# Vector-engine schedule of the input transforms for the second convolution, moved to a table of gaps

A Trainium2 kernel in raw Bass, reviewed for correctness before it was run.

## The reference

~~~python
import numpy as np
import jax
import jax.numpy as jnp
def _softmax(x, axis=-1):
    return jax.nn.softmax(x, axis=axis)
def _gelu(x):
    return jax.nn.gelu(x, approximate=True)
def _silu(x):
    return jax.nn.silu(x)
def _sigmoid(x):
    return jax.nn.sigmoid(x)
def _layernorm(x, axis=-1, eps=1e-05):
    m = jnp.mean(x, axis=axis, keepdims=True)
    v = jnp.var(x, axis=axis, keepdims=True)
    return (x - m) / jnp.sqrt(v + eps)
def _scatter_add(tgt, idx, src, axis=0):
    return tgt.at[idx].add(src)
def _segment_sum(src, seg, n):
    return jax.ops.segment_sum(src, seg, n)
kernel_name = 'mk_conv_seq_d2_conv_nchw128_r2_b4e403'
def setup_inputs(seed: int=0):
    np.random.seed(seed)
    _w = jnp.asarray
    def _rec_inputs():
        import jax
        import jax.numpy as jnp
        _gk = jax.random.key(seed)
        x = -0.000125 + 0.9999 * jax.random.normal(jax.random.fold_in(_gk, 1), (16, 64, 64, 64), jnp.float32)
        return x
    x = _rec_inputs()
    def _L0_conv_setup():
        import jax, jax.numpy as jnp
        import numpy as np
        from jax import lax
        H_STEP = 1.0 / 3.0
        N_STEPS = 3
        def _conv(x, w):
            return lax.conv_general_dilated(x, w, window_strides=(1, 1), padding='SAME', dimension_numbers=('NCHW', 'OIHW', 'NCHW'))
        key = jax.random.key(seed)
        ks = jax.random.split(key, 5)
        B, C, H, W = (16, 64, 64, 64)
        fan_in = C * 9
        return {'x': jax.random.normal(ks[0], (B, C, H, W), dtype=jnp.float32), 'w1': jax.random.normal(ks[1], (C, C, 3, 3), dtype=jnp.float32) * (2.0 / fan_in) ** 0.5, 'b1': jax.random.normal(ks[2], (C,), dtype=jnp.float32) * 0.01, 'w2': jax.random.normal(ks[3], (C, C, 3, 3), dtype=jnp.float32) * (2.0 / fan_in) ** 0.5, 'b2': jax.random.normal(ks[4], (C,), dtype=jnp.float32) * 0.01}
    _L0_conv_all = _L0_conv_setup()
    _L0_conv_in = {k: v for k, v in _L0_conv_all.items() if k in ('w1', 'b1', 'w2', 'b2')}
    del _L0_conv_all
    def _L1_conv_setup():
        import jax, jax.numpy as jnp
        import numpy as np
        MIDC = 64
        HEADS = 8
        HEADC = MIDC // HEADS
        EPS = 1e-05
        def _ln(t, w, b):
            m = t.mean(-1, keepdims=True)
            s = jnp.std(t, axis=-1, ddof=1, keepdims=True)
            return w * ((t - m) / (s + EPS)) + b
        key = jax.random.key(seed)
        ks = jax.random.split(key, 8)
        B, C, H, W = (8, MIDC, 128, 128)
        s = 1.0 / np.sqrt(C)
        x = jax.random.normal(ks[0], (B, C, H, W), dtype=jnp.float32)
        qkv_w = jax.random.normal(ks[1], (3 * C, C), dtype=jnp.float32) * s
        o1_w = jax.random.normal(ks[2], (C, C), dtype=jnp.float32) * s
        o2_w = jax.random.normal(ks[3], (C, C), dtype=jnp.float32) * s
        kln_w = 1.0 + 0.1 * jax.random.normal(ks[4], (HEADS, 1, HEADC), dtype=jnp.float32)
        kln_b = 0.1 * jax.random.normal(ks[5], (HEADS, 1, HEADC), dtype=jnp.float32)
        vln_w = 1.0 + 0.1 * jax.random.normal(ks[6], (HEADS, 1, HEADC), dtype=jnp.float32)
        vln_b = 0.1 * jax.random.normal(ks[7], (HEADS, 1, HEADC), dtype=jnp.float32)
        return {'x': x, 'qkv_w': qkv_w, 'o1_w': o1_w, 'o2_w': o2_w, 'kln_w': kln_w, 'kln_b': kln_b, 'vln_w': vln_w, 'vln_b': vln_b}
    _L1_conv_all = _L1_conv_setup()
    _L1_conv_in = {k: v for k, v in _L1_conv_all.items() if k in ('qkv_w', 'o1_w', 'o2_w', 'kln_w', 'kln_b', 'vln_w', 'vln_b')}
    del _L1_conv_all
    return {'x': x, 'L0_conv_w1': _L0_conv_in['w1'], 'L0_conv_b1': _L0_conv_in['b1'], 'L0_conv_w2': _L0_conv_in['w2'], 'L0_conv_b2': _L0_conv_in['b2'], 'L1_conv_qkv_w': _L1_conv_in['qkv_w'], 'L1_conv_o1_w': _L1_conv_in['o1_w'], 'L1_conv_o2_w': _L1_conv_in['o2_w'], 'L1_conv_kln_w': _L1_conv_in['kln_w'], 'L1_conv_kln_b': _L1_conv_in['kln_b'], 'L1_conv_vln_w': _L1_conv_in['vln_w'], 'L1_conv_vln_b': _L1_conv_in['vln_b']}
def reference(x, L0_conv_w1, L0_conv_b1, L0_conv_w2, L0_conv_b2, L1_conv_qkv_w, L1_conv_o1_w, L1_conv_o2_w, L1_conv_kln_w, L1_conv_kln_b, L1_conv_vln_w, L1_conv_vln_b):
    import jax
    import jax.numpy as jnp
    def _L0_conv_ref(x, w1, b1, w2, b2):
        import jax, jax.numpy as jnp
        import numpy as np
        from jax import lax
        H_STEP = 1.0 / 3.0
        N_STEPS = 3
        def _conv(x, w):
            return lax.conv_general_dilated(x, w, window_strides=(1, 1), padding='SAME', dimension_numbers=('NCHW', 'OIHW', 'NCHW'))
        for _ in range(N_STEPS):
            t = jax.nn.relu(_conv(x, w1) + b1[None, :, None, None])
            x = x + H_STEP * (_conv(t, w2) + b2[None, :, None, None])
        return jax.nn.relu(x)
    def _L1_conv_ref(x, qkv_w, o1_w, o2_w, kln_w, kln_b, vln_w, vln_b):
        import jax, jax.numpy as jnp
        import numpy as np
        MIDC = 64
        HEADS = 8
        HEADC = MIDC // HEADS
        EPS = 1e-05
        def _ln(t, w, b):
            m = t.mean(-1, keepdims=True)
            s = jnp.std(t, axis=-1, ddof=1, keepdims=True)
            return w * ((t - m) / (s + EPS)) + b
        B, C, H, W = x.shape
        hc = C // HEADS
        N = H * W
        qkv = jnp.einsum('oc,bchw->bhwo', qkv_w, x)
        qkv = qkv.reshape(B, N, HEADS, 3 * hc).transpose(0, 2, 1, 3)
        q, k, v = jnp.split(qkv, 3, axis=-1)
        k = _ln(k, kln_w, kln_b)
        v = _ln(v, vln_w, vln_b)
        kv = jnp.einsum('bhnd,bhne->bhde', k, v) / N
        o = jnp.einsum('bhnd,bhde->bhne', q, kv)
        o = o.transpose(0, 2, 1, 3).reshape(B, H, W, C).transpose(0, 3, 1, 2)
        ret = o + x
        u = jnp.einsum('oc,bchw->bohw', o1_w, ret)
        u = jax.nn.gelu(u, approximate=False)
        u = jnp.einsum('oc,bchw->bohw', o2_w, u) + x
        return jax.nn.gelu(u, approximate=False)
    def _gn(v, G=32, eps=1e-05):
        B_, C_, H_, W_ = v.shape
        g = v.reshape(B_, G, C_ // G, H_, W_)
        m = jnp.mean(g, axis=(2, 3, 4), keepdims=True)
        s = jnp.var(g, axis=(2, 3, 4), keepdims=True)
        return ((g - m) / jnp.sqrt(s + eps)).reshape(v.shape)
    def _ln_c(v, eps=1e-06):
        m = jnp.mean(v, axis=1, keepdims=True)
        s = jnp.var(v, axis=1, keepdims=True)
        return (v - m) / jnp.sqrt(s + eps)
    def _ln_t(v, eps=1e-05):
        m = jnp.mean(v, axis=-1, keepdims=True)
        s = jnp.var(v, axis=-1, keepdims=True)
        return (v - m) / jnp.sqrt(s + eps)
    def _to_tokens(v):
        B_, C_, H_, W_ = v.shape
        return v.reshape(B_, C_, H_ * W_).transpose(0, 2, 1)
    def _from_tokens(t, like):
        B_, C_, H_, W_ = like.shape
        return t.transpose(0, 2, 1).reshape(B_, C_, H_, W_)
    x = _L0_conv_ref(x, L0_conv_w1, L0_conv_b1, L0_conv_w2, L0_conv_b2)
    x = _L1_conv_ref(x, L1_conv_qkv_w, L1_conv_o1_w, L1_conv_o2_w, L1_conv_kln_w, L1_conv_kln_b, L1_conv_vln_w, L1_conv_vln_b)
    return x
_drawn_inputs = setup_inputs
def setup_inputs(seed=0):
    import zlib
    import numpy as np
    out = dict(_drawn_inputs(seed))
    spreads = {}
    factors = {'L0_conv_b1': 8.0, 'L0_conv_b2': 8.0}
    for name, (base, spread) in spreads.items():
        noise = np.random.default_rng([zlib.crc32(name.encode()), seed]).standard_normal(out[name].shape)
        drawn = base * np.exp(spread * noise) if base else spread * noise
        out[name] = jnp.asarray(drawn.astype(out[name].dtype))
    for name, factor in factors.items():
        out[name] = (out[name] * factor).astype(out[name].dtype)
    return out
~~~

## The kernel before

This version deadlocked:

~~~text
DeadlockException: Deadlock detected!
simulate(): machine quiescent with 41 timeline(s) still parked — deadlock:
  core 0 I-128: parked on SemWait { wait: SyncWait { sync_type: semaphore, id: 150, ant_name: Some("y_ready"), wait_mode: sem_ge_imm, wait_value: Some(4), wait_reg: None }, receive_overhead_ns: 0 }
  core 0 I-2337: parked on SemWait { wait: SyncWait { sync_type: semaphore, id: 113, ant_name: Some("conv_ready"), wait_mode: sem_ge_imm, wait_value: Some(71), wait_reg: None }, receive_overhead_ns: 11 }
  core 0 I-360: parked on SemWait { wait: SyncWait { sync_type: semaphore, id: 119, ant_name: Some("dx_made"), wait_mode: sem_ge_imm, wait_value: Some(13), wait_reg: None }, receive_overhead_ns: 8 }
  core 0 I-6207: parked on DeviceAcquire { device: Engine { engine: PE, component: WAIT_STAGE }, role: OTHER, parts: DeviceParts { mask: 65535, mode: 0 } }
  core 0 I-6207: parked on SemWait { wait: SyncWait { sync_type: semaphore, id: 114, ant_name: Some("drained"), wait_mode: sem_ge_imm, wait_value: Some(69), wait_reg: None }, receive_overhead_ns: 29 }
  core 0 I-6208: parked on DeviceAcquire { device: Engine { engine: PE, component: WAIT_STAGE }, role: OTHER, parts: DeviceParts { mask: 65535, mode: 0 } }
  core 0 I-6209: parked on DeviceAcquire { device: Engine { engine: PE, component: WAIT_STAGE }, role: OTHER, parts: DeviceParts { mask: 65535, mode: 0 } }
[cut]
~~~

~~~python
import concourse.bass as bass
from concourse import mybir
from contextlib import ExitStack
F32 = mybir.dt.float32
ALU = mybir.AluOpType
ACT = mybir.ActivationFunctionType
AX = mybir.AxisListType
IMAGES, CH, ROWS, COLS = 16, 64, 64, 64
P = 2 * CH
PAIRS = IMAGES // 2
PADDED = COLS + 2
WIDE = 2 * PADDED
STEPS = 3
H_STEP = 1.0 / 3.0
K = 3
BANK = 512
BOTH = 2 * BANK
HEADS, HD = 8, 8
LN_EPS = 1e-5
ONE = CH + 1
X_RING, V_RING = 3, 3
BLOCKS, HALVES, PARTS = 4, 2, 3
SLOTS = 36
TILES = 4
SPAN = TILES * COLS
PLANES = (1, 2, 3, 4, 0, 5)
CHUNK_ROWS = 8
CHUNKS = ROWS // 2 // CHUNK_ROWS
CONV0, CONV1 = "conv0", "conv1"
def phases(it):
    new, old = it, it - 1
    both = [(CONV0, new, 0), (CONV1, old, 1), (CONV1, new, 0), (CONV0, old, 2), (CONV0, new, 1), (CONV1, old, 2)]
    return [p if 0 <= p[1] < PAIRS else None for p in both]
ITERATIONS = PAIRS + 2
GAPS = []
for _it in range(ITERATIONS):
    _gap = 0
    for _nth, _phase in enumerate(phases(_it)):
        if _nth in (0, 3, 4):
            for _b in range(BLOCKS):
                GAPS += [(_it, _gap + 2 * _b + _sub, _phase and (*_phase, _b), _sub) for _sub in range(2)]
            _gap += 2 * BLOCKS
        else:
            GAPS += [(_it, _gap + _u, _phase and (*_phase, _u), 1) for _u in range(HALVES * PARTS)]
            _gap += HALVES * PARTS
UNITS = [unit for _it, _gap, unit, sub in GAPS if unit and sub == 1]
NUMBER = {unit: n for n, unit in enumerate(UNITS)}
CONV0S = [u[:3] for u in UNITS if u[0] == CONV0 and u[3] == 0]
CONV1S = [u[:3] for u in UNITS if u[0] == CONV1 and u[3] == 0]
assert [u[1:] for u in CONV0S] == [u[1:] for u in CONV1S]
FIRST = {u[1:]: n for n, u in enumerate(CONV0S)}
PIXELS, PROJECT, DEVIATION, INVERT, NORMALISE, OUTER, FOLD, UP, DOWN, FINISH, RELU = (
    "pixels", "project", "deviation", "invert", "normalise", "outer", "fold", "up", "down", "finish", "relu")
def steps(kind, *numbers):
    return [(kind, k) for k in numbers]
LATE = {
    1: steps(PIXELS, 0), 2: steps(PROJECT, 0) + steps(PIXELS, 1), 3: steps(PROJECT, 1), 4: steps(PROJECT, 2) + steps(PIXELS, 2),
    5: steps(PROJECT, 3), 6: steps(PIXELS, 3), 7: steps(DEVIATION, 0), 8: steps(INVERT, 0), 9: steps(NORMALISE, 0, 1),
    10: steps(NORMALISE, 2, 3) + steps(OUTER, 0), 11: steps(OUTER, 1, 2), 12: steps(OUTER, 3) + steps(PROJECT, 4),
    14: steps(PROJECT, 5), 15: steps(RELU, 0), 16: steps(PROJECT, 6), 17: steps(RELU, 1), 18: steps(PROJECT, 7),
    19: steps(DEVIATION, 1),
    20: steps(INVERT, 1), 21: steps(NORMALISE, 4, 5), 22: steps(NORMALISE, 6, 7) + steps(OUTER, 4),
    23: steps(OUTER, 5, 6), 24: steps(OUTER, 7), 25: steps(FOLD, 0), 26: steps(FOLD, 1), 27: steps(FOLD, 2),
    28: steps(FOLD, 3) + steps(UP, 0), 29: steps(DOWN, 0) + steps(FINISH, 0),
    30: steps(UP, 1), 31: steps(DOWN, 1) + steps(FINISH, 1), 32: steps(UP, 2), 33: steps(DOWN, 2) + steps(FINISH, 2),
    34: steps(UP, 3), 35: steps(DOWN, 3) + steps(FINISH, 3),
}
LAST = {
    13: (steps(PIXELS, 0) + steps(PROJECT, 0) + steps(PIXELS, 1) + steps(PROJECT, 1) + steps(PIXELS, 2)
         + steps(PROJECT, 2, 3) + steps(PIXELS, 3) + steps(DEVIATION, 0) + steps(INVERT, 0)),
    20: steps(NORMALISE, 0, 1) + steps(OUTER, 0, 1), 21: steps(NORMALISE, 2, 3) + steps(OUTER, 2, 3),
    22: steps(PROJECT, 4) + steps(RELU, 0), 23: steps(PROJECT, 5) + steps(RELU, 1), 24: steps(PROJECT, 6),
    25: steps(PROJECT, 7) + steps(DEVIATION, 1),
    26: steps(INVERT, 1) + steps(NORMALISE, 4, 5) + steps(OUTER, 4),
    27: steps(NORMALISE, 6, 7) + steps(OUTER, 5, 6, 7) + steps(FOLD, 0, 1, 2, 3) + steps(UP, 0),
    36: steps(DOWN, 0) + steps(FINISH, 0), 37: steps(UP, 1), 38: steps(DOWN, 1) + steps(FINISH, 1),
    39: steps(UP, 2), 40: steps(DOWN, 2) + steps(FINISH, 2), 41: steps(UP, 3) + steps(DOWN, 3) + steps(FINISH, 3),
}
def todo(it, gap):
    table = LAST if it == PAIRS else LATE
    return table.get(gap, []) if 0 <= it - 2 < PAIRS else []
RING = [(it - 2, *s) for it, gap, _unit, _sub in GAPS for s in todo(it, gap) if s[0] in (PROJECT, UP, DOWN)]
PROJECTED = (0, 1, 6, 7, 2, 3, 4, 5)
def conv_attention_kernel(nc, x, w1, b1, w2, b2, qkv_w, o1_w, o2_w, kln_w, kln_b, vln_w, vln_b, out):
    ctx = ExitStack()
    with ctx:
        def sb(name, shape):
            return ctx.enter_context(nc.sbuf_tensor(name, shape, F32))
        def sem(name):
            return ctx.enter_context(nc.semaphore(name))
        xs = [sb(f"xs{k}", [P, ROWS + 2, PADDED]) for k in range(X_RING)]
        t = sb("t", [P, SLOTS, 2, PADDED])
        v = [sb(f"v{k}", [P, TILES, 6, 2, PADDED]) for k in range(V_RING)]
        q = sb("q", [P, 4 * TILES, WIDE])
        eo = sb("eo", [P, TILES, 2, WIDE])
        m = sb("m", [P, 4, BANK])
        m_ends = [sb(f"m_ends{k}", [P, 2, BANK]) for k in range(2)]
        sums = sb("sums", [P, 4, BANK])
        dx = [sb(f"dx{h}", [P, 2, 4 * TILES, PADDED]) for h in range(HALVES)]
        kv = sb("kv", [P, 4, 2, 4, 2, ONE])
        rstd = [sb(f"rstd{h}", [P, 4, 2 * BANK // HD]) for h in range(2)]
        g = [sb(f"g{k}", [P, 2, BANK]) for k in range(2)]
        squares = g
        y = [sb(f"y{k}", [P, BOTH]) for k in range(2)]
        w1_t = sb("w1_t", [P, K * K, CH])
        fw = sb("fw", [P, 6, K, CH])
        kvw = sb("kvw", [P, P])
        gw = sb("gw", [P, CH])
        o2 = sb("o2", [P, CH])
        b1_col = sb("b1_col", [P, 1])
        b2_col = sb("b2_col", [P, 1])
        b2_third = sb("b2_third", [P, 1])
        ident = sb("ident", [P, P])
        head_mask = sb("head_mask", [CH, HEADS, HD])
        k_affine = sb("k_affine", [ONE, CH])
        v_affine = sb("v_affine", [ONE, CH])
        ln_cols = sb("ln_cols", [CH, 2])
        q_w = sb("q_w", [ONE, CH])
        o1_t = sb("o1_t", [CH, CH])
        outer_sb = sb("outer_sb", [ONE, 2, ONE])
        half_affine = outer_sb[:, :, 0:CH]
        kv_head = sb("kv_head", [ONE, 2, CH])
        mix = sb("mix", [CH, 2, CH])
        w_raw = [q[0:CH, :, :].rearrange("p r w -> p (r w)")[:, 0:2 * CH * K * K],
                 v[2][0:CH, 0:2, :, :, :].rearrange("p s k i w -> p (s k i w)")[:, 0:2 * CH * K * K]]
        kv_rows = y[0][:, 0:P]
        o_rows = y[0][0:CH, P:2 * P]
        o1_rows = y[0][0:CH, 2 * P:2 * P + CH]
        pixels = y
        kvw_sum = y[1][:, 0:P // HD]
        kvw_mean = y[1][:, 64:64 + P // HD]
        g_first = m[:, 0, 0:K * CH]
        g_total = m[:, 1, 0:K * CH]
        ps = ctx.enter_context(nc.psum_tensor("ps", [P, 8 * BANK], F32))
        conv_ps = [ps[:, BOTH * k:BOTH * (k + 1)] for k in range(2)]
        ring_ps = ps[:, 2 * BOTH:3 * BOTH]
        small_ps = ps[:, 3 * BOTH:4 * BOTH].rearrange("p (i c) -> p i c", i=2)
        outer_ps = small_ps[0:ONE, :, 0:ONE]
        half_ps = small_ps[0:ONE, :, 128:128 + CH]
        head_ps = small_ps[0:CH, :, 192:192 + CH]
        mix_ps = small_ps[0:CH, :, 256:256 + CH]
        gw_ps = small_ps[:, 0, 320:320 + CH]
        w1_ps = ps[:, 0:K * K * CH]
        w2_ps = ring_ps[:, 0:K * K * CH]
        rest_ps = small_ps[:, 1, :]
        w_in = [sem(f"w_in{k}") for k in range(2)]
        biases_in = sem("biases_in")
        rest_in = sem("rest_in")
        zeroed = sem("zeroed")
        ident_made = sem("ident_made")
        pads_made = sem("pads_made")
        mask_made = sem("mask_made")
        transposed = sem("transposed")
        w1_copied = sem("w1_copied")
        rest_made = sem("rest_made")
        setup_step = sem("setup_step")
        weights_made = sem("weights_made")
        conv_ready = sem("conv_ready")
        drained = sem("drained")
        t_read = sem("t_read")
        v_made = sem("v_made")
        sums_made = sem("sums_made")
        ends_made = sem("ends_made")
        dx_made = sem("dx_made")
        x_added = [sem(f"x_added{h}") for h in range(HALVES)]
        x_loaded = [[sem(f"x_loaded{k}_{c}") for c in range(CHUNKS)] for k in range(X_RING)]
        pixels_made = sem("pixels_made")
        relu_done = sem("relu_done")
        proj_ready = sem("proj_ready")
        proj_taken = sem("proj_taken")
        squares_summed = sem("squares_summed")
        std_ready = sem("std_ready")
        std_eps = sem("std_eps")
        rstd_ready = sem("rstd_ready")
        normalised = sem("normalised")
        outer_read = sem("outer_read")
        small_ready = sem("small_ready")
        small_taken = sem("small_taken")
        up_ready = sem("up_ready")
        gelu_done = sem("gelu_done")
        down_ready = sem("down_ready")
        down_added = sem("down_added")
        y_ready = sem("y_ready")
        stored = [sem(f"stored{k}") for k in range(2)]
        REST_DMAS = 1 + 2 * 3 + 1 + 4
        def two_halves(tile, h):
            rows = tile[:, 1:ROWS + 1, 1:COLS + 1].rearrange("p (g r) w -> p g r w", g=4)
            return rows[:, 0:4:3] if h == 0 else rows[:, 1:3]
        block = ctx.enter_context(nc.Block())
        @block.sync
        def _(sp):
            def load_chunk(a, c):
                at = CHUNK_ROWS * c
                for p in range(2):
                    for r in (at, ROWS - CHUNK_ROWS - at):
                        sp.dma_start(xs[a % X_RING][CH * p:CH * p + CH, 1 + r:1 + r + CHUNK_ROWS, 1:COLS + 1],
                                     x[2 * a + p][:, r:r + CHUNK_ROWS, :]).then_inc(x_loaded[a % X_RING][c], 16)
            for c in range(2):
                load_chunk(0, c)
            for p in range(2):
                sp.dma_start(b1_col[CH * p:CH * p + CH, :], b1.rearrange("(c a) -> c a", a=1)).then_inc(biases_in, 16)
                sp.dma_start(b2_col[CH * p:CH * p + CH, :], b2.rearrange("(c a) -> c a", a=1)).then_inc(biases_in, 16)
            for copy in range(2):
                sp.dma_start(w_raw[1][:, CH * K * K * copy:CH * K * K * (copy + 1)],
                             w2.rearrange("o c y x -> o (c y x)")).then_inc(w_in[1], 16)
            for c in range(2, CHUNKS):
                load_chunk(0, c)
            qkv_v = qkv_w.rearrange("(h t d) c -> t h d c", h=HEADS, t=3)
            sp.dma_start(q_w[0:CH, :], qkv_v[0]).then_inc(rest_in, 16)
            for copy in range(2):
                columns = slice(CH * copy, CH * copy + CH)
                sp.dma_start(kv_rows[0:CH, columns], qkv_v[1]).then_inc(rest_in, 16)
                sp.dma_start(kv_rows[CH:P, columns], qkv_v[2]).then_inc(rest_in, 16)
                sp.dma_start(o_rows[:, columns], o2_w).then_inc(rest_in, 16)
            sp.dma_start(o1_rows, o1_w).then_inc(rest_in, 16)
            for k, (w, b, mat) in enumerate(((kln_w, kln_b, k_affine), (vln_w, vln_b, v_affine))):
                sp.dma_start(ln_cols[:, k:k + 1], w.rearrange("h a d -> (h d) a")).then_inc(rest_in, 16)
                sp.dma_start(mat[CH:ONE, :], b.rearrange("h a d -> a (h d)")).then_inc(rest_in, 16)
            for a in range(1, X_RING):
                for c in range(CHUNKS):
                    load_chunk(a, c)
            for a in range(PAIRS):
                for k in range(4):
                    use = 4 * a + k
                    sp.wait_ge(y_ready, use + 1)
                    for p in range(2):
                        sp.dma_start(out[2 * a + p][:, 16 * k:16 * k + 16, :],
                                     y[use % 2][CH * p:CH * p + CH, :].rearrange("p (j w) -> p j w", w=COLS)
                                     ).then_inc(stored[use % 2], 16)
                if a + X_RING < PAIRS:
                    sp.wait_ge(down_added, 4 * a + 4)
                    for c in range(CHUNKS):
                        load_chunk(a + X_RING, c)
            for k in range(2):
                sp.wait_ge(stored[k], 32 * PAIRS * 4 // 2)
        @block.gpsimd
        def _(pool):
            nc.gpsimd.memset(ident[:, :], 0.0).then_inc(zeroed, 1)
            pool.wait_ge(zeroed, 1)
            nc.gpsimd.affine_select(out=ident[:, :], in_=ident[:, :], compare_op=ALU.not_equal, fill=1.0,
                                    base=0, pattern=[[-1, P]], channel_multiplier=1).then_inc(ident_made, 1)
            for tile in xs:
                nc.gpsimd.memset(tile[:, 0:ROWS + 2:ROWS + 1, :], 0.0)
                nc.gpsimd.memset(tile[:, 1:ROWS + 1, 0:PADDED:PADDED - 1], 0.0).then_inc(pads_made, 1)
            nc.gpsimd.memset(t[:, 0:SLOTS, :, :], 0.0).then_inc(pads_made, 1)
            for h in range(HALVES):
                nc.gpsimd.memset(dx[h][:, :, :, 0:PADDED:PADDED - 1], 0.0).then_inc(pads_made, 1)
            nc.gpsimd.memset(kv[:, :, :, :, :, CH:ONE], 1.0).then_inc(pads_made, 1)
            nc.gpsimd.memset(head_mask[:, :, :], 1.0 / (ROWS * COLS)).then_inc(zeroed, 1)
            pool.wait_ge(zeroed, 2)
            nc.gpsimd.affine_select(out=head_mask[:, :, :], in_=head_mask[:, :, :], compare_op=ALU.is_ge, fill=0.0,
                                    base=0, pattern=[[-HD, HEADS], [0, HD]], channel_multiplier=1).then_inc(zeroed, 1)
            pool.wait_ge(zeroed, 3)
            nc.gpsimd.affine_select(out=head_mask[:, :, :], in_=head_mask[:, :, :], compare_op=ALU.is_ge, fill=0.0,
                                    base=HD - 1, pattern=[[HD, HEADS], [0, HD]], channel_multiplier=-1
                                    ).then_inc(mask_made, 1)
            for n, (_conv, a, _s) in enumerate(CONV1S):
                for h in range(HALVES):
                    pool.wait_ge(dx_made, HALVES * n + h + 1)
                    tile = xs[a % X_RING].rearrange("p r w -> p (r w)")
                    for side, row in enumerate((1 + 16 * h, 49 - 16 * h)):
                        nc.gpsimd.dma_start(tile[:, row * PADDED:(row + 16) * PADDED],
                                            dx[h][:, side, :, :].rearrange("p r w -> p (r w)"),
                                            accum_op=ALU.add).then_inc(x_added[h], 16)
        @block.scalar
        def _(act):
            for copy in range(2):
                act.dma_start(w_raw[0][:, CH * K * K * copy:CH * K * K * (copy + 1)],
                              w1.rearrange("o c y x -> o (c y x)")).then_inc(w_in[0], 16)
            act.wait_ge(transposed, 1)
            nc.scalar.activation(w1_t.rearrange("p y o -> p (y o)"), w1_ps, ACT.Copy).then_inc(w1_copied, 1)
            act.wait_ge(biases_in, 16 * 4)
            act.wait_ge(pads_made, X_RING + 1)
            def drain_conv0(unit):
                n = NUMBER[unit]
                b, first = unit[3], FIRST[unit[1:3]]
                act.wait_ge(conv_ready, n + 1)
                if first:
                    act.wait_ge(t_read, 4 * first - 2 if b == 0 else 4 * first)
                at = conv_ps[n % 2].rearrange("p (i j w) -> p i j w", i=2, w=COLS)
                to = t[:, 8 * b + 1:8 * b + 9, :, 1:COLS + 1].rearrange("p j i w -> p i j w")
                main = nc.scalar.activation(to, at, ACT.Relu, bias=b1_col[:, :])
                if b == BLOCKS - 1:
                    for side in range(2):
                        here, there = slice(CH * side, CH * side + CH), slice(CH * (1 - side), CH * (1 - side) + CH)
                        main = nc.scalar.activation(t[here, 8 * BLOCKS + 1, :, 1:COLS + 1], at[there, :, 7, :],
                                                    ACT.Relu, bias=b1_col[there, :])
                main.then_inc(drained, 1)
            def drain_conv1(unit):
                n = NUMBER[unit]
                h, part = unit[3] // PARTS, unit[3] % PARTS
                half = HALVES * FIRST[unit[1:3]] + h
                act.wait_ge(conv_ready, n + 1)
                at = conv_ps[n % 2].rearrange("p (s k e) -> p k s e", s=2, k=2)
                if part < 2:
                    if part == 0 and half:
                        act.wait_ge(sums_made, half)
                    to = m[:, 2 * part:2 * part + 2, :].rearrange("p k (s e) -> p k s e", s=2)
                else:
                    if half >= 2:
                        act.wait_ge(dx_made, half - 1)
                    to = m_ends[half % 2].rearrange("p k (s e) -> p k s e", s=2)
                if part == 0:
                    nc.scalar.activation(to[:, 0], at[:, 0], ACT.Identity, bias=b2_third[:, :], scale=H_STEP)
                    nc.scalar.activation(to[:, 1], at[:, 1], ACT.Copy, scale=H_STEP).then_inc(drained, 1)
                else:
                    nc.scalar.activation(to, at, ACT.Copy, scale=H_STEP).then_inc(drained, 1)
            def attention(a, s):
                kind, k = s
                tile = xs[a % X_RING]
                if kind == PIXELS:
                    if k % 2 == 0:
                        act.wait_ge(x_added[k // 2], 32 * (FIRST[a, STEPS - 1] + 1))
                    if k < 2 and a:
                        act.wait_ge(stored[k % 2], 32 * 2 * a)
                    if k == 0 and a == 0:
                        act.wait_ge(rest_made, 1)
                    if k >= 2:
                        act.wait_ge(proj_ready, 8 * a + 2 * (k - 2) + 2)
                    at = 1 + 8 * PROJECTED[2 * k]
                    nc.scalar.activation(pixels[k % 2].rearrange("p (r w) -> p r w", w=COLS),
                                         tile[:, at:at + 16, 1:COLS + 1], ACT.Relu).then_inc(pixels_made, 1)
                elif kind == RELU:
                    rows = two_halves(tile, k)
                    nc.scalar.activation(rows, rows, ACT.Relu).then_inc(relu_done, 1)
                elif kind == PROJECT:
                    use = 8 * a + k
                    act.wait_ge(proj_ready, use + 1)
                    if use >= 4:
                        act.wait_ge(outer_read, use - 3)
                    nc.scalar.activation(
                        kv[:, k % 4, :, :, :, 0:CH].rearrange("p i j t c -> p (i j t) c"),
                        ring_ps.rearrange("p (g c) -> p g c", c=CH), ACT.Copy)
                    if use >= 2:
                        act.wait_ge(squares_summed, use - 1)
                    if k < 2 and a:
                        act.wait_ge(down_ready, 4 * a)
                    nc.scalar.activation(squares[k % 2].rearrange("p i c -> p (i c)"), ring_ps, ACT.Square
                                         ).then_inc(proj_taken, 1)
                elif kind == DEVIATION:
                    act.wait_ge(squares_summed, 8 * a + 4 * k + 4)
                    nc.scalar.activation(rstd[k][:, :, :], rstd[k][:, :, :], ACT.Sqrt,
                                         scale=1.0 / (HD - 1)).then_inc(std_ready, 1)
                elif kind == UP:
                    use = 4 * a + k
                    act.wait_ge(up_ready, use + 1)
                    if use >= 2:
                        act.wait_ge(down_ready, use - 1)
                    nc.scalar.activation(g[k % 2].rearrange("p i c -> p (i c)"), ring_ps, ACT.Gelu
                                         ).then_inc(gelu_done, 1)
                elif kind == FINISH:
                    use = 4 * a + k
                    act.wait_ge(down_added, use + 1)
                    nc.scalar.activation(y[k % 2][:, :], y[k % 2][:, :], ACT.Gelu).then_inc(y_ready, 1)
            for it, gap, unit, sub in GAPS:
                if unit and sub == 1:
                    if unit[0] == CONV0:
                        drain_conv0(unit)
                    else:
                        if NUMBER[unit] == NUMBER[CONV1S[0] + (0,)]:
                            act.wait_ge(weights_made, 1)
                        drain_conv1(unit)
                for s in todo(it, gap):
                    attention(it - 2, s)
        @block.vector
        def _(dve):
            vec = nc.vector
            linked = 0
            def link(instruction):
                nonlocal linked
                linked += 1
                instruction.then_inc(setup_step, 1)
                dve.wait_ge(setup_step, linked)
            def transform_w():
                rows = [w2_ps[:, K * CH * r:K * CH * (r + 1)] for r in range(K)]
                to = [fw[:, k, :, :].rearrange("p x o -> p (x o)") for k in range(6)]
                dve.wait_ge(biases_in, 16 * 4)
                vec.tensor_scalar(b2_third[:, :], b2_col[:, :], H_STEP, None, ALU.mult)
                dve.wait_ge(transposed, 2)
                for side, (near, far) in enumerate(((0, 2), (2, 0))):
                    half = slice(CH * side, CH * side + CH)
                    vec.tensor_copy(to[5][half], rows[far][half])
                    last = vec.tensor_copy(g_first[half], rows[near][half])
                link(last)
                vec.tensor_scalar(to[0], g_first, 0.25, None, ALU.mult)
                link(vec.tensor_tensor(g_total, g_first, to[5], ALU.add))
                for k, op in ((1, ALU.add), (2, ALU.subtract)):
                    link(vec.tensor_tensor(to[k], g_total, rows[1], op))
                    vec.tensor_scalar(to[k], to[k], -1.0 / 6, None, ALU.mult)
                link(vec.scalar_tensor_tensor(g_total, to[5], 4.0, g_first, ALU.mult, ALU.add))
                for k, factor in ((3, 2.0), (4, -2.0)):
                    link(vec.scalar_tensor_tensor(to[k], rows[1], factor, g_total, ALU.mult, ALU.add))
                    last = vec.tensor_scalar(to[k], to[k], 1.0 / 12, None, ALU.mult)
                last.then_inc(weights_made, 1)
            def make_rest():
                vec.memset(kv_head[CH:ONE, :, :], 0.0)
                vec.memset(q_w[CH:ONE, :], 0.0)
                dve.wait_ge(rest_in, 16 * REST_DMAS)
                dve.wait_ge(ident_made, 1)
                vec.tensor_scalar(k_affine[0:CH, :], ident[0:CH, 0:CH], ln_cols[:, 0:1], None, ALU.mult)
                vec.tensor_scalar(v_affine[0:CH, :], ident[0:CH, 0:CH], ln_cols[:, 1:2], None, ALU.mult)
                dve.wait_ge(transposed, 3)
                heads = rest_ps[:, 0:P].rearrange("p (h d) -> p h d", d=HD)
                link(vec.tensor_reduce(kvw_sum, heads, AX.X, ALU.add))
                link(vec.tensor_scalar(kvw_mean, kvw_sum, 1.0 / HD, None, ALU.mult))
                link(vec.tensor_tensor(kvw.rearrange("p (h d) -> p h d", d=HD), heads,
                                       kvw_mean.rearrange("p (h a) -> p h a", a=1).broadcast_to([P, P // HD, HD]),
                                       ALU.subtract))
                vec.tensor_copy(o2[:, :], rest_ps[:, P:P + CH])
                vec.tensor_copy(o1_t[:, :], rest_ps[0:CH, P + CH:P + 2 * CH]).then_inc(rest_made, 1)
            def transform_t(unit, h, combined):
                half = HALVES * FIRST[unit[1:3]] + h
                at = 16 * h
                dve.wait_ge(drained, NUMBER[unit] + 1)
                if half:
                    dve.wait_ge(v_made, half)
                rows = t.rearrange("p s i w -> p s (i w)")
                vec.tensor_tensor(q[:, :, :], rows[:, at + 2:at + 18, :], rows[:, at:at + 16, :], ALU.subtract
                                  ).then_inc(t_read, 1)
                centre, ahead = (rows[:, at + k:at + k + 16, :].rearrange("p (c r) w -> p c r w", r=4)[:, :, 0:2, :]
                                 for k in (1, 3))
                if combined:
                    dve.wait_ge(dx_made, combined)
                vec.scalar_tensor_tensor(eo[:, :, :, :], centre, -4.0, ahead, ALU.mult, ALU.add).then_inc(t_read, 1)
                step = q.rearrange("p (c r) w -> p c r w", r=4)
                if half >= V_RING:
                    done = CONV1S[(half - V_RING) // HALVES] + (PARTS * ((half - V_RING) % HALVES) + PARTS - 1,)
                    dve.wait_ge(conv_ready, NUMBER[done] + 1)
                to = v[half % V_RING].rearrange("p c k i w -> p c k (i w)")
                dve.wait_ge(t_read, 2 * half + 1)
                vec.scalar_tensor_tensor(to[:, :, 2], step[:, :, 1], 2.0, step[:, :, 2], ALU.mult, ALU.add)
                vec.scalar_tensor_tensor(to[:, :, 3], step[:, :, 1], -2.0, step[:, :, 2], ALU.mult, ALU.add)
                vec.scalar_tensor_tensor(to[:, :, 4:6], step[:, :, 0:2], -4.0, step[:, :, 2:4], ALU.mult, ALU.add)
                dve.wait_ge(t_read, 2 * half + 2)
                vec.tensor_tensor(to[:, :, 0], eo[:, :, 1, :], eo[:, :, 0, :], ALU.add)
                vec.tensor_tensor(to[:, :, 1], eo[:, :, 1, :], eo[:, :, 0, :], ALU.subtract).then_inc(v_made, 1)
            def combine_m(unit, h, transformed):
                n = FIRST[unit[1:3]]
                half = HALVES * n + h
                if half:
                    dve.wait_ge(dx_made, half)
                dve.wait_ge(drained, NUMBER[unit])
                vec.tensor_tensor(sums[:, 0:2, :], m[:, 0:4:2, :], m[:, 1:4:2, :], ALU.add)
                vec.tensor_tensor(sums[:, 2:4, :], m[:, 0:4:2, :], m[:, 1:4:2, :], ALU.subtract
                                  ).then_inc(sums_made, 1)
                a, c, b, d = (sums[:, k, :] for k in range(4))
                if n:
                    dve.wait_ge(x_added[h], 32 * n)
                def rows_of(k):
                    flat = dx[h].rearrange("p s r w -> p (s r w)")
                    side = 4 * TILES * PADDED + (3 - 2 * k) * PADDED
                    return bass.AP(tensor=flat.tensor, offset=flat.offset + k * PADDED + 1,
                                   ap=[list(flat.ap[0]), [side, 2], [4 * PADDED, TILES], [1, COLS]])
                def tiles_of(plane):
                    return plane.rearrange("p (s c w) -> p s c w", s=2, w=COLS)
                dve.wait_ge(sums_made, half + 1)
                for side in range(2):
                    vec.scalar_tensor_tensor(rows_of(2)[:, side], tiles_of(c)[:, side], 2.0, tiles_of(a)[:, side],
                                             ALU.mult, ALU.add)
                vec.tensor_tensor(rows_of(1), tiles_of(b), tiles_of(d), ALU.add)
                dve.wait_ge(v_made, transformed)
                spare = eo.rearrange("p c r w -> p (c r w)")
                first, last = spare[:, 0:BANK], spare[:, BANK:BOTH]
                vec.scalar_tensor_tensor(first, c, 0.5, a, ALU.mult, ALU.add)
                vec.scalar_tensor_tensor(last, d, 4.0, b, ALU.mult, ALU.add).then_inc(ends_made, 1)
                dve.wait_ge(ends_made, half + 1)
                dve.wait_ge(drained, NUMBER[unit] + 1)
                ends = m_ends[half % 2]
                vec.tensor_tensor(rows_of(0), tiles_of(first), tiles_of(ends[:, 0, :]), ALU.add)
                vec.tensor_tensor(rows_of(3), tiles_of(last), tiles_of(ends[:, 1, :]), ALU.add).then_inc(dx_made, 1)
            def attention(a, s):
                kind, k = s
                if kind == PROJECT:
                    dve.wait_ge(proj_taken, 8 * a + k + 1)
                    vec.tensor_reduce(rstd[k // 4][:, k % 4, :],
                                      squares[k % 2].rearrange("p i (h d) -> p (i h) d", d=HD),
                                      AX.X, ALU.add).then_inc(squares_summed, 1)
                elif kind == INVERT:
                    dve.wait_ge(std_ready, 2 * a + k + 1)
                    vec.tensor_scalar(rstd[k][:, :, :], rstd[k][:, :, :], LN_EPS, None, ALU.add).then_inc(std_eps, 1)
                    dve.wait_ge(std_eps, 2 * a + k + 1)
                    vec.reciprocal(rstd[k][:, :, :], rstd[k][:, :, :]).then_inc(rstd_ready, 1)
                elif kind == NORMALISE:
                    dve.wait_ge(rstd_ready, 2 * a + k // 4 + 1)
                    rows = kv[:, k % 4, :, :, :, 0:CH].rearrange("p i j t (h d) -> p (i j t) h d", d=HD)
                    scale = rstd[k // 4][:, k % 4, :].rearrange("p (g h a) -> p g h a", h=HEADS, a=1)
                    vec.tensor_tensor(rows, rows, scale.broadcast_to([P, 2 * 4 * 2, HEADS, HD]), ALU.mult
                                      ).then_inc(normalised, 1)
                elif kind == OUTER and k == 7:
                    dve.wait_ge(outer_read, 8 * a + 8)
                    vec.tensor_copy(outer_sb[:, :, :], outer_ps).then_inc(small_taken, 1)
                elif kind == FOLD:
                    dve.wait_ge(small_ready, 4 * a + k + 1)
                    if k == 0:
                        vec.tensor_copy(half_affine, half_ps).then_inc(small_taken, 1)
                    elif k == 1:
                        for i in range(2):
                            last = vec.tensor_tensor(kv_head[0:CH, i, :], head_ps[:, i, :],
                                                     head_mask.rearrange("p h d -> p (h d)"), ALU.mult)
                        last.then_inc(small_taken, 1)
                    elif k == 2:
                        for i in range(2):
                            last = vec.tensor_tensor(mix[:, i, :], mix_ps[:, i, :], ident[0:CH, 0:CH], ALU.add)
                        last.then_inc(small_taken, 1)
                    else:
                        vec.tensor_copy(gw[:, :], gw_ps).then_inc(small_taken, 1)
                elif kind == DOWN:
                    use = 4 * a + k
                    dve.wait_ge(down_ready, use + 1)
                    if use >= 2:
                        dve.wait_ge(stored[use % 2], 32 * (use // 2))
                    rows = xs[a % X_RING][:, 1 + 16 * k:17 + 16 * k, 1:COLS + 1]
                    vec.tensor_tensor(y[k % 2].rearrange("p (r w) -> p r w", w=COLS),
                                      ring_ps.rearrange("p (r w) -> p r w", w=COLS), rows, ALU.add
                                      ).then_inc(down_added, 1)
            dve.wait_ge(pads_made, X_RING + 4)
            transform_w()
            transformed = combined = 0
            for it, gap, unit, sub in GAPS:
                if unit and sub == 1:
                    if unit[0] == CONV0 and unit[3] >= BLOCKS - HALVES:
                        transform_t(unit, unit[3] - (BLOCKS - HALVES), combined)
                        transformed += 1
                    elif unit[0] == CONV1 and unit[3] % PARTS == PARTS - 1:
                        combine_m(unit, unit[3] // PARTS, transformed)
                        combined += 1
                if (it, gap) == (0, 2 * BLOCKS - 1):
                    dve.wait_ge(mask_made, 1)
                    make_rest()
                for s in todo(it, gap):
                    attention(it - 2, s)
        @block.tensor
        def _(pe):
            mm = nc.tensor.matmul
            def transpose_w1():
                pe.wait_ge(ident_made, 1)
                pe.wait_ge(w_in[0], 32)
                for tap in range(K * K):
                    last = nc.tensor.transpose(w1_ps[:, CH * tap:CH * tap + CH], w_raw[0][:, tap:2 * CH * K * K:K * K],
                                               ident[0:CH, 0:CH])
                last.then_inc(transposed, 1)
            def transpose_w2():
                pe.wait_ge(w_in[1], 32)
                for tap in range(K * K):
                    last = nc.tensor.transpose(w2_ps[:, CH * tap:CH * tap + CH], w_raw[1][:, tap:2 * CH * K * K:K * K],
                                               ident[0:CH, 0:CH])
                last.then_inc(transposed, 1)
            def transpose_rest():
                pe.wait_ge(rest_in, 16 * REST_DMAS)
                nc.tensor.transpose(rest_ps[:, 0:P], kv_rows, ident[:, :])
                nc.tensor.transpose(rest_ps[:, P:P + CH], o_rows, ident[0:CH, 0:CH])
                nc.tensor.transpose(rest_ps[0:CH, P + CH:P + 2 * CH], o1_rows, ident[0:CH, 0:CH]
                                    ).then_inc(transposed, 1)
            def bank_free(unit):
                if NUMBER[unit] >= 2:
                    pe.wait_ge(drained, NUMBER[unit] - 1)
            def convolve_conv0(unit, sub):
                _conv, a, s, b = unit
                tile = xs[a % X_RING]
                if sub == 0:
                    if s == 0:
                        for c in ((0, 1), (2,), (3,), ())[b]:
                            pe.wait_ge(x_loaded[a % X_RING][c], 64 * (a // X_RING + 1))
                        if b == 0:
                            pe.wait_ge(pads_made, min(a + 1, X_RING))
                    else:
                        pe.wait_ge(x_added[min(b, 1)], 32 * (FIRST[a, s - 1] + 1))
                    bank_free(unit)
                to = conv_ps[NUMBER[unit] % 2]
                for tap in (range(0, 5), range(5, K * K))[sub]:
                    r, c = tap // K, tap % K
                    top = slice(8 * b + r, 8 * b + r + 8)
                    last_row = ROWS - 1 - 8 * b + r
                    bottom = slice(last_row, last_row - 8, -1)
                    for side, rows in enumerate((top, bottom)):
                        for p in range(2):
                            half = slice(CH * p, CH * p + CH)
                            last = mm(to[CH * side:CH * side + CH, BANK * p:BANK * p + BANK], w1_t[half, tap, :],
                                      tile[half, rows, c:c + COLS], start=tap == 0, stop=tap == K * K - 1)
                if sub == 1:
                    last.then_inc(conv_ready, 1)
            def convolve_conv1(unit):
                _conv, a, s, k = unit
                h, part = k // PARTS, k % PARTS
                half = HALVES * FIRST[a, s] + h
                if part == 0:
                    if half == 0:
                        pe.wait_ge(weights_made, 1)
                    pe.wait_ge(v_made, half + 1)
                bank_free(unit)
                to = conv_ps[NUMBER[unit] % 2]
                for j in range(2):
                    place = 2 * part + j
                    product = PLANES[place]
                    for c in range(K):
                        for i in range(2):
                            for side in range(2):
                                rows = slice(CH * side, CH * side + CH)
                                tiles = slice(0, TILES) if side == 0 else slice(TILES - 1, None, -1)
                                at = BANK * side + SPAN * j
                                last = mm(to[CH * i:CH * i + CH, at:at + SPAN], fw[rows, product, c, :],
                                          v[half % V_RING][rows, tiles, place, i, c:c + COLS],
                                          start=c == 0, stop=c == K - 1)
                last.then_inc(conv_ready, 1)
            def ring_free(a, s):
                r = RING.index((a, *s))
                if r == 0:
                    return
                b, kind, k = RING[r - 1]
                if kind == PROJECT:
                    pe.wait_ge(proj_taken, 8 * b + k + 1)
                elif kind == UP:
                    pe.wait_ge(gelu_done, 4 * b + k + 1)
                else:
                    pe.wait_ge(down_added, 4 * b + k + 1)
            def attention(a, s):
                kind, k = s
                tile = xs[a % X_RING]
                if kind == PROJECT:
                    if a == 0 and k == 0:
                        pe.wait_ge(rest_made, 1)
                    pe.wait_ge(pixels_made, 4 * a + 1 + k // 2)
                    ring_free(a, s)
                    for j in range(4):
                        for p in range(2):
                            half = slice(CH * p, CH * p + CH)
                            at = BANK * p + P * j
                            last = mm(ring_ps[:, at:at + P],
                                      pixels[k // 2 % 2][half, BANK * (k % 2) + P * j:BANK * (k % 2) + P * j + P],
                                      kvw[half, :], start=True, stop=True)
                    last.then_inc(proj_ready, 1)
                elif kind == OUTER:
                    pe.wait_ge(normalised, 8 * a + k + 1)
                    if k == 0 and a:
                        pe.wait_ge(small_taken, 5 * a)
                    for i in range(2):
                        for j in range(4):
                            last = mm(outer_ps[:, i, :], kv[:, k % 4, i, j, 0, :], kv[:, k % 4, i, j, 1, :],
                                      start=k == 0 and j == 0, stop=k == 7 and j == 3)
                    last.then_inc(outer_read, 1)
                elif kind == FOLD:
                    pe.wait_ge(small_taken, 5 * a + k + 1)
                    for i in range(2):
                        if k == 0:
                            last = mm(half_ps[:, i, :], outer_sb[:, i, :], k_affine[:, :], start=True, stop=True)
                        elif k == 1:
                            last = mm(head_ps[:, i, :], half_affine[:, i, :], v_affine[:, :], start=True, stop=True)
                        elif k == 2:
                            last = mm(mix_ps[:, i, :], kv_head[:, i, :], q_w[:, :], start=True, stop=True)
                        else:
                            last = mm(gw_ps[CH * i:CH * i + CH, :], mix[:, i, :], o1_t[:, :], start=True, stop=True)
                    last.then_inc(small_ready, 1)
                elif kind == UP:
                    if k == 0:
                        pe.wait_ge(small_taken, 5 * a + 5)
                        pe.wait_ge(relu_done, 2 * a + 2)
                    ring_free(a, s)
                    for j in range(2):
                        rows = slice(1 + 16 * k + 8 * j, 9 + 16 * k + 8 * j)
                        for p in range(2):
                            half = slice(CH * p, CH * p + CH)
                            last = mm(ring_ps[CH * j:CH * j + CH, BANK * p:BANK * p + BANK], gw[half, :],
                                      tile[half, rows, 1:COLS + 1], start=True, stop=True)
                    last.then_inc(up_ready, 1)
                elif kind == DOWN:
                    pe.wait_ge(gelu_done, 4 * a + k + 1)
                    ring_free(a, s)
                    for i in range(2):
                        for j in range(2):
                            half = slice(CH * j, CH * j + CH)
                            last = mm(ring_ps[CH * i:CH * i + CH, BANK * j:BANK * j + BANK], o2[half, :],
                                      g[k % 2][half, i, :], start=True, stop=True)
                    last.then_inc(down_ready, 1)
            transpose_w1()
            pe.wait_ge(w1_copied, 1)
            for it, gap, unit, sub in GAPS:
                if unit and unit[0] == CONV0:
                    convolve_conv0(unit, sub)
                elif unit:
                    convolve_conv1(unit)
                if (it, gap) == (0, 1):
                    transpose_w2()
                if (it, gap) == (0, 3):
                    transpose_rest()
                for s in todo(it, gap):
                    attention(it - 2, s)
_INS = ["x", "L0_conv_w1", "L0_conv_b1", "L0_conv_w2", "L0_conv_b2", "L1_conv_qkv_w", "L1_conv_o1_w", "L1_conv_o2_w",
        "L1_conv_kln_w", "L1_conv_kln_b", "L1_conv_vln_w", "L1_conv_vln_b"]
def kernel(**inputs):
    import numpy as np
    import concourse.bacc as bacc
    from concourse.bass_utils import run_bass_kernel_spmd
    nc = bacc.Bacc("TRN2", target_bir_lowering=False, num_devices=1, dynamic_dma_scratch_size=1024)
    arrays, args = {}, []
    for name in _INS:
        a = np.ascontiguousarray(inputs[name])
        arrays[f"in_{name}"] = a
        args.append(nc.dram_tensor(f"in_{name}", a.shape, mybir.dt.from_np(a.dtype), kind="ExternalInput").ap())
    args.append(nc.dram_tensor("out", (IMAGES, CH, ROWS, COLS), F32, kind="ExternalOutput").ap())
    conv_attention_kernel(nc, *args)
    r = run_bass_kernel_spmd(nc, [arrays], core_ids=[0])
    return r.results[0]["out"]
~~~

## The change

The version before deadlocked: the Vector engine waited in the transform at gap 35 for a convolution unit that the Tensor engine could only reach after ScalarE had passed `FINISH 3`, which itself needed the Vector engine. The change takes the transforms out of the conv0 branch and places each one at a gap named in `TRANSFORMS`. The second-half transforms of phases 0 and 4 move from gaps 7 and 35 to gaps 10 and 38. There the unit that frees their slot in the three-deep `v` ring is issued in the same gap, and the attention steps of gap 35 no longer queue behind it.

~~~diff
--- before.py
+++ after.py
@@ -48,8 +48,9 @@
 CONV0S = [u[:3] for u in UNITS if u[0] == CONV0 and u[3] == 0]
 CONV1S = [u[:3] for u in UNITS if u[0] == CONV1 and u[3] == 0]
 assert [u[1:] for u in CONV0S] == [u[1:] for u in CONV1S]
 FIRST = {u[1:]: n for n, u in enumerate(CONV0S)}
+TRANSFORMS = {5: (0, 0), 10: (0, 1), 25: (3, 0), 27: (3, 1), 33: (4, 0), 38: (4, 1)}
 PIXELS, PROJECT, DEVIATION, INVERT, NORMALISE, OUTER, FOLD, UP, DOWN, FINISH, RELU = (
     "pixels", "project", "deviation", "invert", "normalise", "outer", "fold", "up", "down", "finish", "relu")
 def steps(kind, *numbers):
     return [(kind, k) for k in numbers]
@@ -516,13 +517,14 @@
             dve.wait_ge(pads_made, X_RING + 4)
             transform_w()
             transformed = combined = 0
             for it, gap, unit, sub in GAPS:
+                if gap in TRANSFORMS and phases(it)[TRANSFORMS[gap][0]]:
+                    nth, h = TRANSFORMS[gap]
+                    transform_t((*phases(it)[nth], BLOCKS - HALVES + h), h, combined)
+                    transformed += 1
                 if unit and sub == 1:
-                    if unit[0] == CONV0 and unit[3] >= BLOCKS - HALVES:
-                        transform_t(unit, unit[3] - (BLOCKS - HALVES), combined)
-                        transformed += 1
-                    elif unit[0] == CONV1 and unit[3] % PARTS == PARTS - 1:
+                    if unit[0] == CONV1 and unit[3] % PARTS == PARTS - 1:
                         combine_m(unit, unit[3] // PARTS, transformed)
                         combined += 1
                 if (it, gap) == (0, 2 * BLOCKS - 1):
                     dve.wait_ge(mask_made, 1)
~~~

## The check

The check is the build for the chip, then a run in the instruction-level simulator with its race detector on. The run must end, and the outputs must be finite and agree with the reference within bounds. The ways it can end:

A. it passes
B. a data race: two accesses to the same memory (SBUF, PSUM or DRAM) that nothing orders, a PSUM bank conflict among them
C. a semaphore race: a wait that different increments can meet, or an increment or clear that is not ordered with a wait and can change what the wait sees
D. deadlock or hang: instructions wait on each other for ever, whether the build finds the cycle, the simulator stops, or the run times out
E. NaN or inf turns up in an output or on the way
F. wrong values: finite, but they differ from the reference by more than the check allows
G. a read of memory that was never written or still holds another tile's data, or an access out of bounds
H. the build refuses the kernel: no space, an operand or instruction that the hardware rules do not allow, or a check of the builder such as low-precision accumulation
I. the chip stops the program with an error

## The review, before the run

**The old cycle.** In iteration 2 the conv1 phase of (1,2) is units 68 to 73. The transform of (2,1), h=1 is half 15. Its `done` is half 12, unit 70, hence the parked `conv_ready >= 71`. PE needed `drained >= 69` for unit 70. ScalarE sat in `FINISH 3` on `down_added`, which DVE raises only after that transform.

In the new order DVE at gap 35 has only `DOWN 3`. `FINISH 3` ends, ScalarE drains units 68 and 69, and PE issues unit 70 at gap 38. That releases the transform placed first in the same gap.

**The other ring waits, iteration 2.**
- Half 10 (gap 5) needs unit 43, from iteration 1.
- Half 11 (gap 10) needs unit 50, issued by PE at gap 10. That unit needs only unit 48 drained, at gap 8.
- Half 12 (gap 25) needs unit 53, at gap 13. Half 13 (gap 27) needs unit 56, at gap 16. Half 14 (gap 33) needs unit 59, at gap 19.

Later iterations repeat this. In iteration 1, halves 5 and 9 need units 20 and 40, again the units of gaps 10 and 38. Halves 0 to 2 have no ring wait. In iteration 8 only phase 3 has a conv0: half 46 needs half 43's unit from iteration 7, and half 47 needs the unit at gap 10.

**Consumers of the delayed halves.** PE waits `v_made >= half + 1` for half 11 at gap 17 and for half 15 at gap 11 of the next iteration. Both fall after the new places. Half 1 moves past `make_rest` and is needed at gap 17 of iteration 0.

**`t`.** It is single-buffered. Half 15 now reads slots 16 to 33 at gap 38, while ScalarE's next conv0 may begin. Block 0 writes slots 1 to 8 after `4 * first - 2`, so the h=0 reads are over and the ranges are disjoint. Blocks 1 to 3 wait `4 * first`, which includes half 15. This overlap is the least trusted place, and it is closed.

**`q`, `eo`, `sums`.** The order of halves is unchanged, so `dve.wait_ge(v_made, half)` still protects `q`. At gaps 10 and 38 the transform now precedes `combine_m`. The transform waits `dx_made >= combined`, counting only combines already emitted. The combine then waits `v_made >= transformed`, counting the transform just emitted, before it writes `spare` over `eo`. Both counters advance in program order.

**Increment counts.** Each gap occurs once per iteration in `GAPS`, so each transform is emitted once. That is 48 halves, two `t_read` and one `v_made` each. Missing phases give `None` and are skipped, including gap 38 of iteration 8.

**Attention schedules.** Taking PE unit, ScalarE drain, transform, combine, then the todo list as the order inside a gap, every wait in `LATE` and `LAST` points backward. `PIXELS 2` needs `PROJECT 0, 1`. `PROJECT 4` needs `OUTER 0`. `OUTER 2` needs the normalise at gap 10, after that gap's combine. `FINISH k` needs `DOWN k`. `ring_free` follows the same todo order. SP loads pair a+3 after `down_added >= 4a+4`, before gap 0 of the iteration that reads it.

**DMA and semaphores.** `x_added[h]` rises 32 per step, and `dx[h]` is rewritten only after `32 * n`, so two steps' increments cannot mix. `stored` and `x_loaded` are likewise separated by waits.

**PSUM.** A convolution bank pair is reused only after `drained` of unit n−2. The ring has one user at a time. `small_ps` alternates through `small_ready` and `small_taken`. The `outer_ps` accumulation stays open from gap 10 to 24 with no other start in its banks, which matters because a first matmul clears bits over a whole bank (the Trainium skill, "PSUM — Partial Sum Buffer").

**Numerics and unwritten reads.** The transform constants, with planes 3 and 4 doubled, match the `0.5`, `2.0` and `4.0` in `combine_m`. The bias in plane 1 reaches each output row once. The pads, the ones column and row 64 of `kv_head` and `q_w` are written. None of this changes.

What remains is the part of the run after the old deadlock, which that run never reached.

A 80%, B 5%, C 2%, D 6%, E 1%, F 4%, G 1%, H 0.5%, I 0.5%

Forecast: A

## The result

The version passed the check. It also gave the right result on a Trainium2 chip.

## Why

**The earlier deadlock.** In the version before, the parked list shows a wait for `conv_ready` 71 and the Tensor engine's wait for `drained` 69. In code order, with iterations counted from zero, these fall in iteration 2.

- DVE at gap 35 ran the transform of half 15 and only then the attention steps of that gap.
- Half 15 goes into `v[0]`, which half 12 still owned. Half 12's last unit is unit 70, which PE issues at gap 38.
- PE's `bank_free` for unit 70 waits until unit 68 is drained. ScalarE does that at gap 36, after `FINISH 3` at gap 35.
- `FINISH 3` needs `down_added` from `DOWN 3`, which DVE had queued behind the transform.

ScalarE's own parked line is cut. The wait for `y_ready` 4 fits `FINISH 3` not having finished.

**Why the new order ends.** `38: (4, 1)` puts the transform after gap 35's `DOWN 3` on DVE. `FINISH 3` completes, unit 68 is drained and unit 70 is issued. `LATE` has no entry after gap 35, so no attention step can close the cycle again there. `LAST` has steps at gaps 36 to 41, but it serves only iteration 8, where phase 4 is `None` and gap 38 emits no transform. This pair of versions decides the point: one order hangs and the other ends.

**`v`.** `dve.wait_ge(conv_ready, NUMBER[done] + 1)` holds half 15 until unit 70 has read planes 4 and 5 of `v[0]`. A wait one unit shorter would let DVE overwrite them under PE (not run).

**`t`.** Half 15 reads slots 16 to 33 at gap 38. ScalarE cannot meet it with the next conv0: before that it drains unit 71, which waits for `sums_made` 13 from the combine that DVE issues after the transform. In iteration 0 no conv1 unit stands between, so ScalarE may drain the next conv0, whose `first` is 2, while half 3 reads the same slots. Block 0 writes slots 1 to 8 after `t_read` 6, which covers half 2. Block 1 writes slots 9 to 16 after `t_read` 8, which covers half 3. If block 1 used block 0's value, slot 16 would be written while half 3 could still read it (not run).

**`eo`.** At gap 38 the transform comes before the combine of half 12. The transform waits for `dx_made` 12, all the combines emitted so far. `transformed` then becomes 16, and `dve.wait_ge(v_made, transformed)` holds the combine's write of `spare` behind half 15's reads. Moving `transformed += 1` below the combine would make that wait 15, which by itself does not cover half 15's reads of `eo`; the combine's own `dve.wait_ge(sums_made, half + 1)`, on an instruction issued after the transform, would still cover them (not run).

**Counts.** Each gap number appears once per iteration in `GAPS`, and `phases(it)[...]` filters missing phases. So 48 halves are emitted in the same order as before. Every formula built on `half` keeps its meaning, including PE's `v_made` wait, which comes later: gap 17 for phase 0's second half, gap 11 of the next iteration for phase 4's.

**Not settled.** The move from gap 7 to gap 10 is not shown to be needed. The earlier run had already passed iteration 2's gap 7, because PE needed only unit 48 drained to reach unit 50, and ScalarE's step at gap 7 did not depend on the waiting transform. No timing is shown, so any gain in speed is unknown.

## On a chip

A simulator pass leaves open how real DMA timing treats the accumulating DMAs into `xs`: the Trainium skill's page "DMA: Bandwidth & Descriptors" says such a DMA reads its destination and writes it later, and that another write landing in between is lost. The code closes this with disjoint row ranges and waits on `x_added` before the rows are used, and this version did give the right result on a chip. How many chip runs were made is not shown.

## The review in hindsight

The forecast was right. The deciding step was to rebuild the old cycle with numbers and then test the new place against it: "In the new order DVE at gap 35 has only `DOWN 3`. `FINISH 3` ends, ScalarE drains units 68 and 69, and PE issues unit 70 at gap 38." Only unit 68 has to be drained for unit 70, so that sentence asks for slightly more than the code does, without effect on the conclusion.

The review then asked what the delay could break. It took half 15 to overlap the next conv0 in `t`, and closed that with the two `t_read` values and the slot ranges. That overlap cannot occur, because unit 71's wait on `sums_made` keeps ScalarE behind the transform; the same waits and ranges are what guard half 3 in iteration 0. It also checked that both program-order counters still guard `eo` with the transform ahead of the combine.

It treated the move at gap 10 together with the one at gap 38 and did not say that the earlier run had already passed its gap 7 wait.

## What to carry to other kernels

When work is moved later on one engine to break a deadlock, write the old cycle as a list of engine, place and awaited count, and check that the new place comes after the step the other engines were waiting for. Then check what the delay extends: each buffer the moved work reads may now meet its next writer, so compare slot ranges and wait values. Check also that counters used as wait values are still raised in program order around the new place, and that special iterations with another step table do not bring the cycle back.
